# A change to a kernel

A Trainium2 kernel in raw Bass. Each change is traced through the code before it is run; then its result is given, and at the end why.

## The inputs

From the reference program:

~~~python
kernel_name = 'mk_gnn_ffn_d2_gnn_r32_72ac20'
~~~

The reference program's inputs, by name, type and shape:

~~~text
x: float32 [3125, 256]
src: int32 [50000]
dst: int32 [50000]
edge_type_8: int32 [50000]
L0_gnn_basis: float32 [4, 256, 256]
L0_gnn_w_comp: float32 [8, 4]
L0_gnn_bias: float32 [256]
L0_ffn_router_w: float32 [8, 256]
L0_ffn_w1: float32 [8, 682, 256]
L0_ffn_w2: float32 [8, 256, 682]
L0_ffn_w3: float32 [8, 682, 256]
L1_gnn_W_root: float32 [256, 256]
L1_gnn_W_neigh: float32 [256, 256]
L1_gnn_b: float32 [256]
L1_ffn_router_w: float32 [8, 256]
L1_ffn_w1: float32 [8, 256, 256]
L1_ffn_b1: float32 [8, 256]
L1_ffn_w2: float32 [8, 256, 256]
L1_ffn_b2: float32 [8, 256]
~~~

## The kernel

This version passes the check below. Parts that the changes do not touch are left out, as marked.

~~~python
from contextlib import ExitStack
import concourse.bass as bass
from concourse import mybir
F32 = mybir.dt.float32
F16 = mybir.dt.float16
BF16 = mybir.dt.bfloat16
I32 = mybir.dt.int32
ALU = mybir.AluOpType
ACT = mybir.ActivationFunctionType
AX_X = mybir.AxisListType.X
P = 128
N, D = 3125, 256
T = -(-N // P)
NP = T * P
E = 50000
C = 392
NREL, NBASES = 8, 4
KS = 416
X, TOPK = 8, 2
# ... lines 20 to 31 left out
CP = C - C_SCAT
PB, PR = 4, 3
# ... lines 34 to 36 left out
GB = 8
BPW = 4
TG = 5
XB = 4
A_ROW = T * P
A_TILE = P * A_ROW
A_SIZE = T * A_TILE
U = 4
CG = 100
CODED = 4 * CG
BITS = 12
ONE = 2047
EQUAL = 32 * 32 * 32
NPART = 3
NORM_ENDS = (5, 10, 15, 20, 24, T)
# ... lines 52 to 57 stand in the diff
LINK_PARTS = (0, 320, C)
LATE = 23
ZERO = 800
assert C * P >= E and CP % PB == 0 and KS % (2 * GB) == 0 and GB % BPW == 0
# ... lines 62 to 67 stand in the diff
    rel_table = nc.dram_tensor("rel_table", [NP * NREL, D], F32)
    hn_tables = [nc.dram_tensor(f"hn_table{i}", [NP, D], F32) for i in range(2)]
    sorted_edges = nc.dram_tensor("sorted_edges", [P * KS, 1], I32)
    links = nc.dram_tensor("links", [A_SIZE + U * P, 1], F32)
    results = nc.dram_tensor("results", [CM * P, D], F32)
    with ExitStack() as ctx:
        def sb(name, shape, dt=F32):
            return ctx.enter_context(nc.sbuf_tensor(name, shape, dt))
        def sem(name):
            return ctx.enter_context(nc.semaphore(name))
        x = sb("x", [P, T, D])
        hn = sb("hn", [P, T, D])
# ... lines 80 to 83 left out
        choice_h = sb("choice_h", [P, P + KM + 2 * CM], F16)
# ... lines 85 to 97 left out
        dedupe_h = sb("dedupe_h", [P, 8 * P], F16)
# ... lines 99 to 101 left out
        dump = sb("dump", [P, U])
        link_at = sb("link_at", [P, C])
# ... lines 104 to 107 left out
        bucket = sort_work[:, 0:2 * C].rearrange("p (l c) -> p l c", l=2)
        msort = sort_work[:, :].rearrange("p (i e c) -> p i e c", i=2, e=X)
        place = sb("place", [P, C], I32)
        load = sb("load", [P, C], I32)
        perm_pos = sb("perm_pos", [P, 2 * CP])
        row_of, col_of = perm_pos[:, 0:CP], perm_pos[:, CP:2 * CP]
        link_i = perm_pos[:, 0:C].bitcast(I32)
# ... lines 115 to 134 left out
        deg = sb("deg", [P, 2, T])
        needs = sb("needs", [1, 2], I32)
# ... lines 137 to 140 left out
        def at(off, *shape, dt=F32, parts=P):
            n = 1
            for d in shape:
                n *= d
            n = n // 2 if dt in (F16, BF16) else n
            assert off + n <= ARENA
            v = arena[0:parts, off:off + n]
            if dt != F32:
                v = v.bitcast(dt)
            names = "abc"[:len(shape)]
            if len(shape) > 1:
                v = v.rearrange(f"p ({' '.join(names)}) -> p {' '.join(names)}", **dict(zip(names[:-1], shape)))
            return v
        hot_sort, scan_sort = at(0, T, C, dt=F16), at(T * C, T, C)
        hot_flat, scan_flat = at(0, T * C, dt=F16), at(T * C, T * C)
        o = 2 * T * C
        basis_sb = at(o, NREL, D)
        comp_mask, comp = gloc[:, 0:2 * P].rearrange("p (k z) -> p k z", k=2), at(o + NREL * D, 2, P)
        zT = at(o + NREL * D + 2 * P, 2, P)
        perm_hot = at(o + NREL * D + 4 * P, PR * PB, P, dt=F16)
        perm_b = at(o + NREL * D + 4 * P + PR * PB * P // 2, PR * PB, P, dt=F16)
        o += 2 * NREL * D
        rel_out = at(o, 2, NREL * D)
        raw = at(o, 3, C, dt=I32)
        work_i = at(o + 3 * C, 3, C, dt=I32)
        work_f = at(o + 6 * C, 2, C)
        o += 2 * NREL * D
        count_h = at(o, KS + P, dt=F16)
        count_cols, count_rows = count_h[:, 0:KS], count_h[:, KS:KS + P]
        o += (KS + P) // 2
        perm_a = at(o, PR * PB, P, dt=F16)
        o += PR * PB * P // 2
        perm_col = at(o, PR * PB, KS, dt=F16)
        part_i = at(4 * C, CP, dt=I32)
        raw_codes = at(0, CG * P, dt=I32)
        codes = at(CG * P, CG * P, dt=F16)
        w13 = at(0, 4, X * H0)
        o = 4 * X * H0
        gath = [at(o + b * D, D) for b in range(2 * GB)]
        hot = at(o + 2 * GB * D, 2 * GB, P)
        zeros = at(ARENA - 3 * ZERO, ZERO)
        w2a = at(o, NHC - 1, X * D)
        acc0 = hn[:, :, :]
        hnf = hn[:, :, :].rearrange("p a b -> p (a b)")
# ... lines 185 to 194 left out
        y_back = at(0, CM, D)
        HOTS = CM * (P + 2 * KM) // 2
        hot_rows = [at(o, CM, P, dt=F16) for o in (ARENA - HOTS, 0)]
        hot_cols = [at(o + CM * P // 2, CM, 2 * KM, dt=F16) for o in (ARENA - HOTS, 0)]
        W2_EARLY = (ARENA - HOTS - 4 * X * H0) // (X * D)
        PW = D + 2
        parts = at(0, 2 * NPART * T * PW, dt=BF16).rearrange("p (i j t d) -> p i j t d", i=2, j=NPART, t=T)
# ... lines 202 to 208 stand in the diff
        w_layer1, bias1 = at(o, 2, 2 * D), at(o + 4 * D, D)
        sums = at(o, T, D + 1)
        e1w1, e1w2 = at(CM * D, 2, X * D), at(CM * D + 2 * X * D, 2, X * D)
        e1b = at(CM * D + 4 * X * D, 2, X * D)
        ps = ctx.enter_context(nc.psum_tensor("ps", [P, 8, 512], F32))
# ... lines 214 to 216 left out
        edges_in, consts_in, x_in, wc_in, layer0_in = map(
            sem, "edges_in consts_in x_in wc_in layer0_in".split())
        z_mm, z_in, perm_hot_out, perm_scaled = map(sem, "z_mm z_in perm_hot_out perm_scaled".split())
        set_pool, pad_set, zero_set, lists_init = map(
            sem, "set_pool pad_set zero_set lists_init".split())
        dve_step, ranked, counted, edges_placed, tokens_placed = map(
            sem, "dve_step ranked counted edges_placed tokens_placed".split())
        list_in, list_ready = map(sem, "list_in list_ready".split())
        word_out, words_in, perm_out, permuted = map(sem, "word_out words_in perm_out permuted".split())
        scattered = sem("scattered")
        stat_out, scaled, centered = map(sem, "stat_out scaled centered".split())
        var_out, std_out, normed, turned, turned_in, routed = map(
            sem, "var_out std_out normed turned turned_in routed".split())
        comp_out, rel_mm, rel_copied = map(sem, "comp_out rel_mm rel_copied".split())
        rel_stored = [sem("rel_stored0"), sem("rel_stored1")]
        gathered = [sem(f"gathered{b}") for b in range(2 * GB)]
        hot_out, summed, added = map(sem, "hot_out summed added".split())
        raw_in, bits_out, codes_out, same_mm, same_in, links_known = map(
            sem, "raw_in bits_out codes_out same_mm same_in links_known".split())
        zeros_set, links_zeroed, links_added, links_turned, dense_mm = map(
            sem, "zeros_set links_zeroed links_added links_turned dense_mm".split())
# ... lines 238 to 243 stand in the diff
        experts_known = sem("experts_known")
        hn_stored = [sem(f"hn_stored{i}") for i in range(2)]
        xs_in = [sem(f"xs_in{j}") for j in range(XB)]
        xs_turned, xsT_in, h_mm, act_out, hid_out, hid_turned, hidT_act, hidT_dve, y_mm, y_out = map(
            sem, "xs_turned xsT_in h_mm act_out hid_out hid_turned hidT_act hidT_dve y_mm y_out".split())
        ys_stored = [sem("ys_stored0"), sem("ys_stored1")]
        biased = sem("biased")
        back = [sem(f"back{g}") for g in range(CM // TG)]
        combined, root_mm, root_out, pre_out, h_raw, h_out = map(
            sem, "combined root_mm root_out pre_out h_raw h_out".split())
        needs_part, needs_mm, needs_out = map(sem, "needs_part needs_mm needs_out".split())
        gg_out, tanh_out, tanh_added, out_stored = map(
            sem, "gg_out tanh_out tanh_added out_stored".split())
        passed = {e: sem(f"passed_{e}") for e in ("sp", "pool", "act", "dve", "pe")}
# ... lines 258 to 263 left out
                eng.sem_inc(passed[e], 1)
        def result_order():
            return [choice * T + t for t in range(0, T, TG) for choice in range(TOPK)]
        def perm_span(t, g):
# ... lines 268 to 279 stand in the diff
            if t < T - 1:
                u = 2 * t - 27
                return [(u + j, 3 + 10 * j, 10 + 10 * j) for j in range(2) if u + j < NORM_ENDS[3]]
            return [(NORM_ENDS[3] + j, 16 + j, 21 + j) for j in range(4)]
# ... lines 284 to 298 left out
        def _(sp):
            full = (T - 1) * P
            for i, name in enumerate(("src", "dst", "et")):
# ... lines 302 to 310 left out
            sp.dma_start(col_need, a["c_need"].to_broadcast([P, C])).then_inc(consts_in, 16)
# ... lines 312 to 343 left out
            for t in range(T):
                hold("sp", sp, added, 8 * t)
                sp.dma_start(links[t * A_TILE:(t + 1) * A_TILE, :].rearrange("(p i c) o -> p i (c o)", p=P, c=ZERO),
                             zeros.unsqueeze(1).to_broadcast([P, A_ROW // ZERO, ZERO])).then_inc(links_zeroed, 16)
            sp.dma_start(links[A_SIZE:A_SIZE + U * P, :].rearrange("(p c) o -> p (c o)", p=P), zeros[:, 0:U]
# ... lines 349 to 365 left out
            def load_results(l):
                for j in range(2):
                    sp.wait_ge(ys_stored[j], 16 * (KM // 2) * (l + 1))
                for c in result_order():
# ... lines 370 to 372 left out
                    if whole < TG:
                        at_ = (c + whole) * P
                        sp.dma_start(y_back[0:N - full, c + whole, :], results[at_:at_ + N - full, :]
                                     ).then_inc(back[c // TG], 16)
            store_table(hn_tables[0], hn, normed, T, hn_stored[0])
# ... lines 378 to 386 left out
                sp.dma_start(w2[k][0:n, :].rearrange("p (e d) -> p e d", e=X),
                             a["w2"][:, k * HC:k * HC + n, :].rearrange("e h d -> h e d")).then_inc(w2_in, 16)
            load_results(0)
            for i, name in enumerate(("W_root", "W_neigh")):
# ... lines 391 to 400 stand in the diff
                sp.dma_start(hn_tables[1][t0 * P:t1 * P, :].rearrange("(t p) d -> p t d", p=P), hn[:, t0:t1, :]
# ... lines 402 to 419 stand in the diff
                                 a[name][:, k * P:(k + 1) * P, :].rearrange("e c h -> c e h")).then_inc(e1_in, 16)
            store_group(len(NORM_ENDS) - 1)
            for k in range(2):
                sp.dma_start(e1b[:, k, :], a[f"e1b{k + 1}"].to_broadcast([P, X * D])).then_inc(e1_in, 16)
# ... lines 424 to 432 left out
        def _(pool):
# ... lines 434 to 450 left out
            def add_links(batch):
                if batch * U in LINK_PARTS:
                    pool.wait_ge(links_known, LINK_PARTS.index(batch * U) + 1)
                if batch:
                    pool.wait_ge(links_added, 16 * U * batch)
                for k in range(batch * U, (batch + 1) * U):
                    pool.indirect_dma_start(
                        links[:, :], bass.IndirectOffsetOnAxis(ap=link_i[:, k:k + 1], axis=0),
                        shared[:, k:k + 1], None, compute_op=ALU.add,
                    ).then_inc(links_added, 16)
            def slots(l):
                g = l * KM
                pool.wait_ge(tokens_placed, l + 1)
                pool.wait_ge(hn_stored[l], 16 * (len(NORM_ENDS) if l else T // TG))
# ... lines 465 to 504 left out
        def _(act):
# ... lines 506 to 508 left out
            def turn(n, used, per=1, base=0):
                def body(t, j):
# ... lines 511 to 513 left out
                    act.copy(hT[:, j, :, :].rearrange("p k d -> p (k d)"), ps[:, 6 + j, 0:D]).then_inc(turned_in, 1)
                return body
            def normalise():
                act.wait_ge(scaled, 1)
                for t in range(T + 1):
                    if t < T:
                        act.activation(hn[:, t, :], x[:, t, :], ACT.Identity, bias=mean[:, t:t + 1]).then_inc(centered, 1)
# ... lines 521 to 524 left out
            def z_copy(t):
# ... lines 526 to 528 left out
                act.copy(zT[:, t % 2, :], ps[:, 6 + t % 2, D:D + P]).then_inc(z_in, 1)
            def hT_copy(t):
# ... lines 531 to 533 left out
                act.copy(hT[:, t % 2, :, :].rearrange("p k d -> p (k d)"), ps[:, 6 + t % 2, 0:D]).then_inc(turned_in, 1)
            def relations():
# ... lines 536 to 538 left out
                for t in range(T):
# ... lines 540 to 545 left out
                    for g in range(4):
# ... lines 547 to 549 left out
                        act.copy(rel_out[:, t % 2, g * 512:(g + 1) * 512], ps[:, g, :]).then_inc(rel_copied, 1)
            def scale_rows(first, end):
                for i in range(first, end):
# ... lines 553 to 555 left out
                    for b in range(PB):
                        c, at_ = i * PB + b, i % PR * PB + b
                        last = act.activation(perm_b[:, at_, :], perm_hot[:, at_, :], ACT.Copy, scale=part_b[:, c:c + 1])
# ... lines 559 to 564 left out
            def count_same():
                for k in range(CODED):
# ... lines 567 to 570 left out
                    act.activation(same, same, ACT.Relu, bias=code_of[:, 2:3],
# ... lines 572 to 575 left out
            def experts(l):
                g = l * KM
                def xsT_copy(k, j):
                    hold("act", act, xs_turned, k + (g + 1))
                    hold("act", act, h_mm, k + (g - 1))
                    act.copy(xsT[:, j, :, :].rearrange("p k d -> p (k d)"), ps[:, 5, 0:D]).then_inc(xsT_in, 1)
# ... lines 582 to 596 left out
                def hidT_copy(k, j):
                    hold("act", act, hid_turned, k + (g + 1))
                    hold("act", act, y_mm, k + (g - 1))
                    if l == 0:
                        act.copy(hidT[0:HC, j, 0:4, :], ps[0:HC, 6, :].rearrange("p (k d) -> p k d", k=4)
                                 ).then_inc(hidT_act, 1)
                    else:
                        act.copy(hidT[:, j, 0:2, :], ps[:, 6 + j, 0:D].rearrange("p (k d) -> p k d", k=2)
# ... lines 605 to 607 left out
                slot(1, 1)
                with act.Fori(1, KM // 2 - 1) as i:
                    slot(i * 2, 0)
                    slot(i * 2 + 1, 1)
                slot(KM - 2, 0)
# ... lines 613 to 661 stand in the diff
                act.activation(rstd[:, ts], rstd[:, ts], ACT.Sqrt).then_inc(std_out, 1)
            def turn_unit(u):
                act.wait_ge(turned, 3 * T + u + 1)
                if u >= 4:
                    act.wait_ge(routed, T + u - 3)
                act.copy(hT[:, u % 4, :, :].rearrange("p k d -> p (k d)"), turned_at(u)).then_inc(turned_in, 1)
            def tanh_parts():
                for t in range(T):
                    if t in NORM_ENDS:
                        std_group(NORM_ENDS.index(t))
                    for half, (c0, c1) in enumerate(zip(HALVES, HALVES[1:])):
# ... lines 673 to 680 stand in the diff
                std_group(len(NORM_ENDS) - 1)
                turn_unit(T - 1)
            std(1)
            normalise()
            relations()
            count_same()
            std(2)
            pairs(act, turn(1, routed))
            softmax_exp(1)
            experts(0)
# ... lines 691 to 697 stand in the diff
        @block.tensor
        def _(pe):
            pe.wait_ge(consts_in, 160)
            pe.wait_ge(set_pool, 1)
# ... lines 702 to 706 left out
            def turned_tiles(n, source, use, first=0, end=T, norm=None):
                def turn(t):
# ... lines 709 to 712 left out
                    for k in range(2):
                        last = pe.transpose(ps[:, 6 + t % 2, k * P:(k + 1) * P], source(t, k), ident)
# ... lines 715 to 721 left out
            def hn_half(t, k):
                return hn[:, t, k * P:(k + 1) * P]
# ... lines 724 to 758 left out
            def permute(first, end):
                for i in range(first, end):
                    pe.wait_ge(perm_scaled, i + 1)
                    pe.wait_ge(perm_out, i + 1)
                    for b in range(PB):
                        n, at_ = i * PB + b, i % PR * PB + b
                        for part, rows in enumerate((perm_a, perm_b)):
                            last = pe.matmul(ps[:, 4 + part, 0:KS], rows[:, at_, :], perm_col[:, at_, :],
# ... lines 767 to 792 left out
            def same_edges(k):
                if k in CODE_PARTS:
                    pe.wait_ge(codes_out, CODE_PARTS.index(k) + 1 if k < CG else 4)
                if k >= 3:
                    pe.wait_ge(same_in, k - 2)
                group, c, u = slice(k // CG * 32, k // CG * 32 + 32), k % CG, k % U
                to = ps[:, 4 + k % 3, :]
                pe.matmul(to, codes[group, c * P:(c + 1) * P], codes[group, (c - u) * P:(c - u + U) * P],
                          start=True, stop=False)
                pe.matmul(to, ident_h, before_h[:, (U - 1 - u) * P:(2 * U - 1 - u) * P], start=False, stop=True
# ... lines 803 to 813 left out
            def first_dense(s):
                if s >= 4:
                    pe.wait_ge(pre_out, s - 3)
                i, ends = first_piece(s), CHUNKS[s // T]
                for c0, c1 in zip(ends, ends[1:]):
                    pe.wait_ge(links_turned, i + 1)
                    for c in range(c0, c1):
                        for j, part in enumerate(range(NPART) if c < ends[-1] - 1 else (1, 2, 0)):
                            w = D + 1 if part == 0 else D
                            last = pe.matmul(ps[:, s % 4, 0:w], links_h[:, i % 2, (c - c0) * P:(c - c0 + 1) * P],
                                             parts[:, 0, part, c, 0:w], start=(c == ends[0] and j == 0),
# ... lines 825 to 837 stand in the diff
                            if c == use_c:
                                route_unit(u)
                        for part in range(NPART):
                            last = pe.matmul(ps[:, n % 2, :], links_h[:, i % 2, (c - c0) * P:(c - c0 + 1) * P],
                                             parts[:, :, part, c, 0:D], start=(c == 0 and part == 0),
                                             stop=(c == T - 1 and part == NPART - 1))
                    last.then_inc(dense_mm, 1)
# ... lines 845 to 852 left out
            def experts(l):
# ... lines 854 to 904 left out
                def slots(k0, group=None, last=False):
                    word = pe.value_load(expert_words[0:1, bass.ds(k0 // XB if isinstance(k0, int) else group, 1)],
                                         min_val=0, max_val=X ** (XB + 2) - 1)
# ... lines 908 to 951 left out
            experts(0)
            pe.wait_ge(wl_in, 48)
            turned_tiles(2, hn_half, root_tile, norm=2)
            pe.wait_ge(root_out, T)
# ... lines 956 to 962 stand in the diff
            count(3, X)
            place_tokens(1)
            experts(1)
        @block.vector
        def _(dve):
            steps = [0]
            def then(ins):
                steps[0] += 1
                ins.then_inc(dve_step, 1)
                dve.wait_ge(dve_step, steps[0])
            def also(ins):
                steps[0] += 1
                ins.then_inc(dve_step, 1)
# ... lines 976 to 979 left out
            def rank_items(buckets, b, c, hots, scans, hots_flat, scans_flat, result):
                for j in range(b):
                    also(dve.tensor_scalar(hots[:, j, :], buckets, float(j), None, ALU.is_equal))
                dve.wait_ge(dve_step, steps[0])
                then(dve.tensor_tensor_scan(scans_flat, hots_flat, hots_flat, 0.0, ALU.add, ALU.max))
                then(dve.tensor_copy(upto[:, 1:b + 1], scans[:, :, c - 1]))
                dve.tensor_tensor(cnt[:, 0, 0:b], upto[:, 1:b + 1], upto[:, 0:b], ALU.subtract).then_inc(ranked, 1)
# ... lines 987 to 992 left out
                then(dve.tensor_tensor(cnt[:, 3, 0:b], cnt[:, 2, 0:b], cnt[:, 1, 0:b], ALU.subtract))
                then(dve.tensor_tensor(cnt[:, 3, 0:b], cnt[:, 3, 0:b], ps[:, 4, 416:416 + b], ALU.add))
                then(dve.scalar_tensor_tensor(cnt[:, 3, 0:b], cnt[:, 3, 0:b], -1.0, upto[:, 0:b], ALU.add, ALU.subtract))
                for j in range(b):
                    also(dve.scalar_tensor_tensor(scans[:, j, :], scans[:, j, :], cnt[:, 3, j:j + 1], hots[:, j, :],
                                                  ALU.add, ALU.mult))
                dve.wait_ge(dve_step, steps[0])
                then(dve.tensor_reduce(result, scans.rearrange("p b c -> p c b"), AX_X, ALU.add))
            count_no = [0]
            def slot_experts(b, n, compare, result):
                ends = cnt[0:1, 2, 0:b]
                cmp = compare.rearrange("p (k b) -> p k b", b=b)
                then(dve.tensor_tensor(cmp, over_n(ends, n), over_p(tok_starts, b), ALU.is_le))
                then(dve.tensor_reduce(scan_row[:, 0:n], cmp, AX_X, ALU.add))
                then(dve.tensor_scalar(result, scan_row[:, 0:n], float(b - 1), None, ALU.min))
            def pack_experts():
                n = KM // XB
                word = scan_row[:, 0:n]
                of = [slot_expert[:, i:i + (n - 1) * XB + 1:XB] for i in range(XB + 2)]
                then(dve.tensor_copy(word, of[-1]))
                for i in range(XB, -1, -1):
                    then(dve.scalar_tensor_tensor(word, word, float(X), of[i], ALU.mult, ALU.add))
                dve.tensor_copy(expert_words[:, :], word).then_inc(experts_known, 1)
            scan_row = gloc[0:1, :]
            def slot_blocks():
                cmp = scan_sort[:, 0:BPW, 0:T]
                then(dve.tensor_tensor(cmp, over_n(cnt[:, 2, 0:T], BPW), over_p(word_starts, T), ALU.is_le))
                of = slot_word[:, :]
                then(dve.tensor_reduce(of, cmp, AX_X, ALU.add))
                then(dve.tensor_scalar(of, of, float(T - 1), None, ALU.min))
# ... lines 1023 to 1025 left out
                dve.tensor_copy(slot_word_i[:, :], of[:, 0:1]).then_inc(word_out, 1)
            def read_edges():
# ... lines 1028 to 1038 left out
                to = link_at[:, :]
# ... lines 1040 to 1072 left out
            def edge_bits(n):
                if n == 0:
                    dve.wait_ge(raw_in, 128)
                c0, c1 = CODE_PARTS[n:n + 2]
                of = raw_codes[:, c0 * P:c1 * P]
                dve.tensor_tensor(of, of, bit_of[:, :].to_broadcast([P, (c1 - c0) * P]), ALU.bitwise_and
                                  ).then_inc(bits_out, 1)
            def place_links(n):
                cs = slice(*LINK_PARTS[n:n + 2])
                dve.wait_ge(same_in, CODED if n else cs.stop)
                same, at_, other = shared[:, cs], link_at[:, cs], load[:, cs].bitcast(F32)
# ... lines 1084 to 1091 left out
                dve.tensor_tensor(link_i[:, cs], at_, drop, ALU.add).then_inc(links_known, 1)
# ... lines 1093 to 1099 left out
            def layer_norm(n):
# ... lines 1101 to 1120 left out
                with dve.Fori(0, T // n_) as i:
                    for u in range(n_):
                        t = bass.ds(i * n_ + u, 1)
                        dve.tensor_scalar(hn[:, t, :], x[:, t, :], mean[:, t], rstd[:, t],
                                          ALU.subtract, ALU.mult).then_inc(normed, 1)
# ... lines 1126 to 1137 left out
            def columns_needed():
                of = place[:, :].bitcast(F32)
                for j in range(2):
                    then(dve.scalar_tensor_tensor(of, bucket[:, 0, :], float(CHUNKS[j][-1]), col_need, ALU.is_lt, ALU.mult))
                    ins = dve.tensor_reduce(need_part[:, j:j + 1], of, AX_X, ALU.max)
# ... lines 1143 to 1146 left out
            def edge_sums():
# ... lines 1148 to 1153 left out
                def add(i, h):
                    for b in range(h * GB, (h + 1) * GB):
                        k = i * (2 * GB) + b
                        if b % BPW == 0:
                            word = i * (2 * GB // BPW) + b // BPW
                            blocks = dve.value_load(block_of[0:1, bass.ds(word, 1)], min_val=0, max_val=T ** BPW - 1)
# ... lines 1160 to 1162 left out
                        to = acc0[:, bass.ds(blk, 1), :]
                        dve.tensor_tensor(to, to, sums_at(b).unsqueeze(1), ALU.add).then_inc(added, 1)
# ... lines 1165 to 1174 left out
                n, parts = KS // GB // 2, len(CODE_PARTS) - 1
                for i in range(parts):
                    body(i)
                    edge_bits(i)
                with dve.Fori(parts, LATE) as i:
                    body(i)
                place_links(0)
                for i in range(LATE, n):
# ... lines 1183 to 1207 stand in the diff
                    dve.wait_ge(dense_mm, first_piece(s + 1))
                    part = ps[:, s % 4, 0:D + 1]
                    if j == 0:
                        dve.tensor_copy(sums[:, n, :], part).then_inc(pre_out, 1)
                    else:
# ... lines 1213 to 1249 stand in the diff
                    if t + 1 in NORM_ENDS:
                        last_norm(NORM_ENDS.index(t + 1))
            def last_norm(g):
                ts = slice(*(0, *NORM_ENDS)[g:g + 2])
# ... lines 1254 to 1259 left out
                then(dve.tensor_tensor(r, st[:, :, 1], st[:, :, 4], ALU.subtract))
# ... lines 1261 to 1266 left out
                then(dve.reciprocal(r, r))
                for t in range(ts.start, ts.stop):
                    dve.tensor_scalar(hn[:, t, :], x[:, t, :], mean[:, t:t + 1], rstd[:, t:t + 1],
                                      ALU.subtract, ALU.mult).then_inc(normed, 1)
                dve.wait_ge(normed, 3 * T + ts.stop)
                then(dve.tensor_tensor(x[:, ts, :], x[:, ts, :], hn[:, ts, :], ALU.add))
            def route(l):
                flat = [lg[:, i, :, :] for i in range(4)]
                if l == 0:
# ... lines 1276 to 1278 left out
                    dve.tensor_scalar(needs[:, :], most, float(16 * U), None, ALU.max).then_inc(needs_out, 1)
# ... lines 1280 to 1282 left out
                dve.tensor_tensor(flat[1], flat[0], over_p(tops[:, 0, :], X), ALU.subtract).then_inc(lgm_out, 1)
                dve.wait_ge(exp_out, l + 1)
                then(dve.tensor_reduce(tops[:, 0, :], flat[1], AX_X, ALU.add))
                then(dve.reciprocal(tops[:, 0, :], tops[:, 0, :]))
# ... lines 1287 to 1300 left out
                then(dve.reciprocal(tops[:, 1, :], tops[:, 1, :]))
# ... lines 1302 to 1315 left out
                for c in range(0, CM, HG):
# ... lines 1317 to 1322 left out
                    dve.wait_ge(dve_step, steps[0])
# ... lines 1324 to 1388 left out
            def combine(l):
                done = l * CM
                for c0 in result_order():
                    parts = 2 if (c0 + TG) % T == 0 else 1
                    dve.wait_ge(back[c0 // TG], 16 * parts * (l + 1))
                    if c0 >= T:
                        dve.wait_ge(combined, done)
                    for c in range(c0, c0 + TG):
# ... lines 1397 to 1422 left out
            gated_hidden()
            combine(0)
            layer_norm(3)
            then(dve.memset(parts[:, 0, 0, :, D], 1.0))
            root_parts()
# ... lines 1428 to 1434 stand in the diff
            combine(1)
def kernel(**inputs):
    import numpy as np
    import concourse.bacc as bacc
    from concourse.bass_utils import run_bass_kernel_spmd as run
    def c(name):
        return np.ascontiguousarray(inputs[name])
    def edges(name, fill):
        v = np.full(P * C, fill, np.int32)
        v[:E] = inputs[name]
        return np.ascontiguousarray(v.reshape(C, P).T)
    def by_column(name):
        v = np.full((CODED, P), NP, np.int32)
        v[:C] = edges(name, NP).T
# ... lines 1449 to 1458 left out
    arrays = {
# ... lines 1460 to 1462 left out
        "c_dedupe": np.concatenate([np.eye(P), np.full((P, (U - 1) * P), ONE), np.where(i[None, :] < i[:, None], ONE, 0),
                                    np.zeros((P, (U - 1) * P))], 1).astype(np.float16),
        "c_codes": np.stack([64.0 / 2.0 ** bit, np.full(P, -32.0), np.full(P, 1.0 - EQUAL)], 1).astype(np.float32),
        "c_bits": (1 << bit).astype(np.int32).reshape(P, 1),
        "c_dump": (A_SIZE + np.arange(U)[None, :] * P + i[:, None]).astype(np.float32),
        "c_need": (16 * U * (np.arange(C) // U + 1)).astype(np.float32).reshape(1, C),
# ... lines 1469 to 1485 left out
    aps = {n: nc.dram_tensor("in_" + n, v.shape, mybir.dt.from_np(v.dtype), kind="ExternalInput").ap()
           for n, v in arrays.items()}
    out = nc.dram_tensor("out", (N, D), F32, kind="ExternalOutput").ap()
# ... lines 1489 to 1491 left out
~~~

## The check

Each version is built for the chip and then run in the instruction-level simulator with its race detector on. The run must end, and the outputs must be finite and agree with the reference within bounds. A version can fail by a data race, a semaphore race, a deadlock, NaN or inf, wrong values, a read of memory that it has not written, or a refusal by the build. The simulator fills memory that was never written with NaN and refuses most reads of bytes that still belong to an earlier tile.

## Change 1, to the kernel above

~~~diff
--- before.py
+++ after.py
@@ -52,6 +52,9 @@
 CHUNKS = ((0, 8, 16), (16, 22), (22, T))
 HALVES = (0, 13, T)
 PIECE = 13
+LASTS = CHUNKS[-1][-1] - CHUNKS[-1][0]
+ROWS = 4
+LAG2 = 5
 ADDS_EARLY = 9
 LAG = 2 * GB
 CODE_PARTS = (0, 28, 52, 76, 100)
@@ -62,6 +65,7 @@
 assert KS >= (E + T * (P - 1)) // P and KM >= (N * TOPK + X * (P - 1)) // P and T % 2 and KM % 2 == 0
 assert CODED + LAG <= KS and all(c % U == 0 for c in CODE_PARTS + LINK_PARTS) and LINK_PARTS[1] + LAG <= LATE * 2 * GB
 assert all(b - a <= PIECE for ends in (*CHUNKS, HALVES) for a, b in zip(ends, ends[1:]))
+assert LASTS <= ROWS and ROWS == 4 and 4 * ROWS + PIECE >= PIECE + 2 * LASTS
 assert T % TG == 0 and C % U == 0 and CG % U == 0 and CODED >= C and NP < 1 << BITS and A_SIZE + U * P < 1 << 24
 assert T ** BPW < 1 << 24 and P * PACK + N * NREL < 1 << 24 and NP * NREL <= PACK
 def program(nc, a, out):
@@ -202,7 +206,10 @@
         o = NPART * T * PW
         links_f = at(o, 2, PIECE * P)
         links_h = at(o + 2 * PIECE * P, 2, PIECE * P, dt=F16)
-        o += 3 * PIECE * P
+        tail_f = at(o, 2, 2 * ROWS * P)
+        rows_links = at(o + 2 * PIECE * P, 2, 2 * ROWS * P, dt=F16)
+        last_links = at(o + 2 * PIECE * P + 2 * ROWS * P, 2, 2 * LASTS * P, dt=F16)
+        o += 3 * PIECE * P + P
         rest = at(o, 2, D)
         square = at(o + 2 * D, 2, D)
         o += 4 * D
@@ -238,6 +245,10 @@
         links_in = [sem("links_in0"), sem("links_in1")]
         first_part, rest_out, second_part, third_part = map(
             sem, "first_part rest_out second_part third_part".split())
+        h_first, h_rest, h_second, h_third = map(sem, "h_first h_rest h_second h_third".split())
+        sq_first, sq_rest, sq_second, sq_third = map(sem, "sq_first sq_rest sq_second sq_third".split())
+        tail_in = [sem("tail_in0"), sem("tail_in1")]
+        tail_turned, last_mm, rows_mm = map(sem, "tail_turned last_mm rows_mm".split())
         w13_in, w2_in, e1_in, wl_in = map(sem, "w13_in w2_in e1_in wl_in".split())
         lgm_out, exp_out, hots_out, tok_permuted = map(
             sem, "lgm_out exp_out hots_out tok_permuted".split())
@@ -268,12 +279,23 @@
             q, n, groups = (t - PERM_FROM) * 4 + g, CP // PB, (T - PERM_FROM) * 4
             return q * n // groups, (q + 1) * n // groups
         def pieces():
-            return [(n, *span) for ends in (*CHUNKS, HALVES) for n in range(T) for span in zip(ends, ends[1:])]
+            return [(n, *span) for ends in CHUNKS[:-1] for n in range(T) for span in zip(ends, ends[1:])]
         def first_piece(s):
-            counts = [len(ends) - 1 for ends in (*CHUNKS, HALVES)]
+            counts = [len(ends) - 1 for ends in CHUNKS[:-1]]
             return sum(counts[s2 // T] for s2 in range(s))
-        FIRSTS = len(CHUNKS) * T
+        FIRSTS = (len(CHUNKS) - 1) * T
         PASS2 = first_piece(FIRSTS)
+        PAIRS = -(-T // 2)
+        def row_piece(n, half):
+            return PASS2 + 2 * (n - ROWS) + half
+        def last_step(g):
+            return max(2 * g - 3, 0)
+        def rows_step(g):
+            return 2 * g + 4
+        def tail_order():
+            return sorted([(last_step(g), 0, g) for g in range(PAIRS)] + [(rows_step(g), 1, g) for g in range(PAIRS)])
+        def tail_place(kind, g):
+            return [of[1:] for of in tail_order()].index((kind, g))
         def router_units(t):
             if t < T - 4:
                 return [(t - 6, 3, 10)] if t >= 6 else []
@@ -391,10 +413,17 @@
                 sp.dma_start(w_layer1[:, :, i * D:(i + 1) * D], a[name].rearrange("(k p) d -> p k d", p=P)).then_inc(wl_in, 16)
             sp.dma_start(bias1, a["bias1"].to_broadcast([P, D])).then_inc(wl_in, 16)
             def links_needed(j):
-                if j == len(CHUNKS) - 1:
-                    sp.wait_ge(links_added, 16 * C)
-                else:
-                    sp.wait_ge(links_added, sp.value_load(needs[0:1, j:j + 1], min_val=16 * U, max_val=16 * C))
+                sp.wait_ge(links_added, sp.value_load(needs[0:1, j:j + 1], min_val=16 * U, max_val=16 * C))
+            def load_piece(i, n, c0, c1):
+                sp.dma_start(links_f[:, i % 2, 0:(c1 - c0) * P],
+                             links[n * A_TILE:(n + 1) * A_TILE, :].rearrange("(p c) o -> p (c o)", p=P)[:, c0 * P:c1 * P]
+                             ).then_inc(links_in[i % 2], 16)
+            def load_tail(m, kind, g):
+                n0, n1, c0, c1 = (0, ROWS, 2 * g, min(2 * g + 2, T)) if kind else (2 * g, min(2 * g + 2, T), CHUNKS[-1][0], T)
+                w = (c1 - c0) * P
+                sp.dma_start(tail_f[:, m % 2, 0:(n1 - n0) * w].rearrange("p (n w) -> p n w", w=w),
+                             links[n0 * A_TILE:n1 * A_TILE, :].rearrange("(n p c) o -> p n (c o)", p=P, c=A_ROW)[:, :, c0 * P:c1 * P]
+                             ).then_inc(tail_in[m % 2], 16)
             def store_group(g):
                 t0, t1 = (0, *NORM_ENDS)[g:g + 2]
                 sp.wait_ge(normed, 3 * T + t1)
@@ -402,18 +431,29 @@
                              ).then_inc(hn_stored[1], 16)
             sp.wait_ge(needs_out, 1)
             for i, (n, c0, c1) in enumerate(pieces()):
-                if c0 == HALVES[0] and i >= PASS2 and n - 4 in NORM_ENDS:
-                    store_group(NORM_ENDS.index(n - 4))
-                for j in range(len(CHUNKS)):
+                for j in range(len(CHUNKS) - 1):
                     if i == first_piece(j * T):
                         links_needed(j)
                 if i >= 2:
                     sp.wait_ge(links_turned, i - 1)
-                sp.dma_start(links_f[:, i % 2, 0:(c1 - c0) * P],
-                             links[n * A_TILE:(n + 1) * A_TILE, :].rearrange("(p c) o -> p (c o)", p=P)[:, c0 * P:c1 * P]
-                             ).then_inc(links_in[i % 2], 16)
+                load_piece(i, n, c0, c1)
+            sp.wait_ge(links_added, 16 * C)
+            sp.wait_ge(links_turned, PASS2)
+            for m, (_, kind, g) in enumerate(tail_order()):
+                if m >= 2:
+                    sp.wait_ge(tail_turned, m - 1)
+                load_tail(m, kind, g)
+            sp.wait_ge(tail_turned, 2 * PAIRS)
+            for n in range(ROWS, T):
+                if n - 4 in NORM_ENDS:
+                    store_group(NORM_ENDS.index(n - 4))
+                for half, (c0, c1) in enumerate(zip(HALVES, HALVES[1:])):
+                    i = row_piece(n, half)
+                    if i >= PASS2 + 2:
+                        sp.wait_ge(links_turned, i - 1)
+                    load_piece(i, n, c0, c1)
             store_group(NORM_ENDS.index(24))
-            sp.wait_ge(dense_mm, len(pieces()))
+            sp.wait_ge(dense_mm, row_piece(T, 0))
             for k in range(2):
                 for name, w in (("e1w1", e1w1), ("e1w2", e1w2)):
                     sp.dma_start(w[:, k, :].rearrange("p (e h) -> p e h", e=X),
@@ -613,49 +653,74 @@
                 slot(KM - 1, 1, last=True)
                 if l == 1:
                     hidT_copy(KM - 1, 1)
-            def second(n, t, i):
-                act.wait_ge(rest_out, n * T + t + 1)
-                act.copy(parts[:, i, 1, t, 0:D], rest[:, t % 2, :]).then_inc(second_part, 1)
+            def second(t):
+                act.wait_ge(rest_out, t + 1)
+                act.copy(parts[:, 0, 1, t, 0:D], rest[:, t % 2, :]).then_inc(second_part, 1)
             def root_parts():
                 for t in range(T):
                     turn(2, root_mm)(t, t % 2)
                     if t >= 1:
                         neigh_part(t - 1)
                     if t >= 2:
-                        second(0, t - 2, 0)
+                        second(t - 2)
                 neigh_part(T - 1)
-                second(0, T - 2, 0)
-                second(0, T - 1, 0)
+                second(T - 2)
+                second(T - 1)
             def neigh_part(t):
                 act.wait_ge(root_mm, t + 1)
                 act.copy(parts[:, 0, 0, t, 0:D], ps[:, t % 4, D:2 * D]).then_inc(first_part, 1)
-            def turn_links(i):
-                n, c0, c1 = pieces()[i]
+            def turn_links(i, width):
                 act.wait_ge(links_in[i % 2], 16 * (i // 2 + 1))
-                if i >= 2:
+                if i == PASS2:
+                    act.wait_ge(last_mm, T)
+                    act.wait_ge(rows_mm, T - 1)
+                elif i == PASS2 + 1:
+                    act.wait_ge(rows_mm, T)
+                elif i >= 2:
                     act.wait_ge(dense_mm, i - 1)
-                act.copy(links_h[:, i % 2, 0:(c1 - c0) * P], links_f[:, i % 2, 0:(c1 - c0) * P]).then_inc(links_turned, 1)
+                act.copy(links_h[:, i % 2, 0:width * P], links_f[:, i % 2, 0:width * P]).then_inc(links_turned, 1)
+            def turn_half(n, half):
+                turn_links(row_piece(n, half), HALVES[half + 1] - HALVES[half])
+            def turn_tail(kind, g):
+                m, pair = tail_place(kind, g), min(2, T - 2 * g)
+                act.wait_ge(tail_in[m % 2], 16 * (m // 2 + 1))
+                if g >= 2:
+                    act.wait_ge(rows_mm if kind else last_mm, 2 * g - 2)
+                w = pair * P * (ROWS if kind else LASTS)
+                to = rows_links if kind else last_links
+                act.copy(to[:, g % 2, 0:w], tail_f[:, m % 2, 0:w]).then_inc(tail_turned, 1)
             def h_parts():
-                last = first_piece(FIRSTS - T)
-                for i in range(last + 1):
-                    turn_links(i)
-                for t in range(T):
-                    turn_links(last + t + 1)
-                    act.wait_ge(h_raw, t + 1)
-                    act.activation(hn[:, t, :], hn[:, t, :], ACT.Relu).then_inc(h_out, 1)
-                    act.wait_ge(h_out, t + 1)
-                    act.copy(parts[:, 1, 0, t, 0:D], hn[:, t, :]).then_inc(first_part, 1)
-                    if t:
-                        second(1, t - 1, 1)
-                second(1, T - 1, 1)
-            def square_parts():
-                turn_links(PASS2 + 1)
+                for i, (n, c0, c1) in enumerate(pieces()):
+                    turn_links(i, c1 - c0)
                 act.wait_ge(dense_mm, PASS2)
-                for t in range(T):
-                    act.activation(parts[:, 0, 0, t, 0:D], hn[:, t, :], ACT.Square).then_inc(first_part, 1)
-                    if t:
-                        second(2, t - 1, 0)
-                second(2, T - 1, 0)
+                for g in range(PAIRS):
+                    if last_step(g) == 0:
+                        turn_tail(0, g)
+                for t in range(max(T + 2, rows_step(PAIRS - 1) + 1)):
+                    if 1 <= t <= T:
+                        second_of_h(t - 1)
+                    if t < T:
+                        act.wait_ge(h_raw, t + 1)
+                        act.activation(hn[:, t, :], hn[:, t, :], ACT.Relu).then_inc(h_out, 1)
+                        act.wait_ge(h_out, t + 1)
+                        act.copy(parts[:, 1, 0, t, 0:D], hn[:, t, :]).then_inc(h_first, 1)
+                    for g in range(PAIRS):
+                        if t and last_step(g) == t:
+                            turn_tail(0, g)
+                        if rows_step(g) == t:
+                            turn_tail(1, g)
+                    if 1 <= t <= T:
+                        if t > CHUNKS[-1][0]:
+                            act.wait_ge(last_mm, T)
+                        act.activation(parts[:, 0, 0, t - 1, 0:D], hn[:, t - 1, :], ACT.Square).then_inc(sq_first, 1)
+                    if 2 <= t <= T + 1:
+                        second_of_square(t - 2)
+            def second_of_h(t):
+                act.wait_ge(h_rest, t + 1)
+                act.copy(parts[:, 1, 1, t, 0:D], rest[:, t % 2, :]).then_inc(h_second, 1)
+            def second_of_square(t):
+                act.wait_ge(sq_rest, t + 1)
+                act.copy(parts[:, 0, 1, t, 0:D], square[:, t % 2, :]).then_inc(sq_second, 1)
             def std_group(g):
                 ts = slice(*(0, *NORM_ENDS)[g:g + 2])
                 act.wait_ge(var_out, 4 + g)
@@ -673,8 +738,8 @@
                         for u, turn_c, _ in router_units(t):
                             if c0 <= turn_c < c1:
                                 turn_unit(u)
-                        if t + 1 < T:
-                            turn_links(PASS2 + 2 * (t + 1) + half)
+                        if ROWS <= t + 1 < T:
+                            turn_half(t + 1, half)
                     act.wait_ge(gg_out, t + 1)
                     act.activation(rest[:, t % 2, :], rest[:, t % 2, :], ACT.Tanh, scale=deg[:, 1, t:t + 1]
                                    ).then_inc(tanh_out, 1)
@@ -691,7 +756,6 @@
             std(3)
             root_parts()
             h_parts()
-            square_parts()
             tanh_parts()
             softmax_exp(2)
             experts(1)
@@ -825,13 +889,35 @@
                                              stop=(c == ends[-1] - 1 and j == NPART - 1))
                     last.then_inc(dense_mm, 1)
                     i += 1
+            def last_rows(t):
+                pe.wait_ge(tail_turned, tail_place(0, t // 2) + 1)
+                pe.wait_ge(pre_out, FIRSTS + t - 3)
+                c0, at_ = CHUNKS[-1][0], t % 2 * LASTS
+                for c in range(c0, T):
+                    for j, part in enumerate(range(NPART) if c < T - 1 else (1, 2, 0)):
+                        w = D + 1 if part == 0 else D
+                        last = pe.matmul(ps[:, t % 4, 0:w], last_links[:, t // 2 % 2, (at_ + c - c0) * P:(at_ + c - c0 + 1) * P],
+                                         parts[:, 0, part, c, 0:w], start=(c == c0 and j == 0),
+                                         stop=(c == T - 1 and j == NPART - 1))
+                last.then_inc(last_mm, 1)
+            def first_rows(c):
+                pe.wait_ge(tail_turned, tail_place(1, c // 2) + 1)
+                pe.wait_ge(h_third, c + 1)
+                pe.wait_ge(sq_third, c + 1)
+                pair = min(2, T - c // 2 * 2)
+                for n in range(ROWS):
+                    at_ = n * pair + c % 2
+                    for part in range(NPART):
+                        last = pe.matmul(ps[:, 4 + n, :], rows_links[:, c // 2 % 2, at_ * P:(at_ + 1) * P],
+                                         parts[:, :, part, c, 0:D], start=(c == 0 and part == 0),
+                                         stop=(c == T - 1 and part == NPART - 1))
+                last.then_inc(rows_mm, 1)
             def second_dense(n):
-                pe.wait_ge(pre_out, FIRSTS + max(n - 1, 0))
-                i = first_piece(FIRSTS + n)
+                pe.wait_ge(pre_out, FIRSTS + T + max(n - 1, ROWS))
+                i = row_piece(n, 0)
                 for c0, c1 in zip(HALVES, HALVES[1:]):
                     pe.wait_ge(links_turned, i + 1)
                     for c in range(c0, c1):
-                        pe.wait_ge(third_part, 2 * T + c + 1)
                         for u, turn_c, use_c in router_units(n):
                             if c == turn_c:
                                 turn_unit(u)
@@ -956,7 +1042,12 @@
             pe.wait_ge(third_part, T)
             for s in range(FIRSTS):
                 first_dense(s)
-            for n in range(T):
+            for t in range(T + LAG2):
+                if t < T:
+                    last_rows(t)
+                if t >= LAG2:
+                    first_rows(t - LAG2)
+            for n in range(ROWS, T):
                 second_dense(n)
             turn_unit(T - 1)
             route_unit(T - 1)
@@ -1183,25 +1274,23 @@
                     body(i)
                 add(n - 1, 1)
                 dve.wait_ge(added, KS)
-            def rest_of_first(n, t, source):
-                dve.wait_ge(first_part, n * T + t + 1)
-                if n * T + t >= 2:
-                    dve.wait_ge(third_part, n * T + t - 1)
-                i = 1 if n == 1 else 0
-                dve.tensor_tensor(rest[:, t % 2, :], source, parts[:, i, 0, t, 0:D], ALU.subtract).then_inc(rest_out, 1)
-            def third(n, t):
-                dve.wait_ge(second_part, n * T + t + 1)
-                i = 1 if n == 1 else 0
-                dve.tensor_tensor(parts[:, i, 2, t, 0:D], rest[:, t % 2, :], parts[:, i, 1, t, 0:D], ALU.subtract
+            def rest_of_first(t, source):
+                dve.wait_ge(first_part, t + 1)
+                if t >= 2:
+                    dve.wait_ge(third_part, t - 1)
+                dve.tensor_tensor(rest[:, t % 2, :], source, parts[:, 0, 0, t, 0:D], ALU.subtract).then_inc(rest_out, 1)
+            def third(t):
+                dve.wait_ge(second_part, t + 1)
+                dve.tensor_tensor(parts[:, 0, 2, t, 0:D], rest[:, t % 2, :], parts[:, 0, 1, t, 0:D], ALU.subtract
                                   ).then_inc(third_part, 1)
             def root_parts():
                 dve.wait_ge(wl_in, 48)
                 for t in range(T):
-                    rest_of_first(0, t, ps[:, t % 4, D:2 * D])
+                    rest_of_first(t, ps[:, t % 4, D:2 * D])
                     dve.tensor_tensor(hn[:, t, :], ps[:, t % 4, 0:D], bias1, ALU.add).then_inc(root_out, 1)
                     if t:
-                        third(0, t - 1)
-                third(0, T - 1)
+                        third(t - 1)
+                third(T - 1)
             def chunk_sums(j):
                 for n in range(T):
                     s = j * T + n
@@ -1213,37 +1302,65 @@
                         dve.wait_ge(pre_out, s - T + 1)
                         dve.tensor_tensor(sums[:, n, :], sums[:, n, :], part, ALU.add).then_inc(pre_out, 1)
             def h_tiles():
-                for t in range(T + 2):
+                for t in range(T + 3):
+                    s, least = FIRSTS + t, deg[:, 1, min(t, T - 1):min(t, T - 1) + 1]
                     if t < T:
-                        s, least = FIRSTS - T + t, deg[:, 1, t:t + 1]
-                        dve.wait_ge(dense_mm, first_piece(s + 1))
+                        dve.wait_ge(last_mm, t + 1)
                         dve.wait_ge(pre_out, s - T + 1)
-                        dve.tensor_tensor(sums[:, t, :], sums[:, t, :], ps[:, s % 4, 0:D + 1], ALU.add).then_inc(pre_out, 1)
+                        dve.tensor_tensor(sums[:, t, :], sums[:, t, :], ps[:, t % 4, 0:D + 1], ALU.add).then_inc(pre_out, 1)
+                    if 1 <= t <= T:
+                        rest_of_h(t - 1)
+                    if t < T:
                         dve.wait_ge(pre_out, s + 1)
-                        then(dve.tensor_scalar(least, sums[:, t, D:D + 1], 1.0, None, ALU.max))
-                        then(dve.reciprocal(least, least))
+                        also(dve.tensor_scalar(least, sums[:, t, D:D + 1], 1.0, None, ALU.max))
+                    if 2 <= t <= T + 1:
+                        square_of(t - 2)
+                    if t < T:
+                        dve.wait_ge(dve_step, steps[0])
+                        also(dve.reciprocal(least, least))
+                    if t >= 3:
+                        third_of_square(t - 3)
+                    if t < T:
+                        dve.wait_ge(dve_step, steps[0])
                         dve.scalar_tensor_tensor(hn[:, t, :], sums[:, t, 0:D], least, hn[:, t, :], ALU.mult, ALU.add
                                                  ).then_inc(h_raw, 1)
-                    if 1 <= t <= T:
-                        rest_of_first(1, t - 1, hn[:, t - 1, :])
-                    if t >= 2:
-                        third(1, t - 2)
-            def square_tiles():
-                for t in range(T):
-                    then(dve.tensor_tensor(square[:, t % 2, :], hn[:, t, :], hn[:, t, :], ALU.mult))
-                    rest_of_first(2, t, square[:, t % 2, :])
-                    if t:
-                        third(2, t - 1)
-                third(2, T - 1)
+                    if 2 <= t <= T + 1:
+                        rest_of_square(t - 2)
+                        third_of_h(t - 2)
+            def rest_of_h(t):
+                dve.wait_ge(h_first, t + 1)
+                if t >= 2:
+                    dve.wait_ge(h_third, t - 1)
+                dve.tensor_tensor(rest[:, t % 2, :], hn[:, t, :], parts[:, 1, 0, t, 0:D], ALU.subtract).then_inc(h_rest, 1)
+            def third_of_h(t):
+                dve.wait_ge(h_second, t + 1)
+                dve.tensor_tensor(parts[:, 1, 2, t, 0:D], rest[:, t % 2, :], parts[:, 1, 1, t, 0:D], ALU.subtract
+                                  ).then_inc(h_third, 1)
+            def square_of(t):
+                if t >= 2:
+                    dve.wait_ge(sq_third, t - 1)
+                also(dve.tensor_tensor(square[:, t % 2, :], hn[:, t, :], hn[:, t, :], ALU.mult))
+            def rest_of_square(t):
+                dve.wait_ge(sq_first, t + 1)
+                dve.wait_ge(dve_step, steps[0])
+                dve.tensor_tensor(square[:, t % 2, :], square[:, t % 2, :], parts[:, 0, 0, t, 0:D], ALU.subtract
+                                  ).then_inc(sq_rest, 1)
+            def third_of_square(t):
+                dve.wait_ge(sq_second, t + 1)
+                dve.tensor_tensor(parts[:, 0, 2, t, 0:D], square[:, t % 2, :], parts[:, 0, 1, t, 0:D], ALU.subtract
+                                  ).then_inc(sq_third, 1)
             def diff_tiles():
                 for t in range(T):
-                    pair, h = ps[:, t % 2, :], hn[:, t, :]
+                    pair, h = ps[:, 4 + t if t < ROWS else t % 2, :], hn[:, t, :]
                     gg, hh = rest[:, t % 2, :], square[:, t % 2, :]
                     also(dve.scalar_tensor_tensor(hh, h, sums[:, t, D:D + 1], h, ALU.mult, ALU.mult))
-                    dve.wait_ge(dense_mm, first_piece(FIRSTS + t + 1))
+                    if t < ROWS:
+                        dve.wait_ge(rows_mm, T)
+                    else:
+                        dve.wait_ge(dense_mm, row_piece(t + 1, 0))
                     then(dve.scalar_tensor_tensor(gg, pair[:, D:2 * D], -2.0, h, ALU.mult, ALU.mult))
                     dve.tensor_tensor(gg, gg, pair[:, 0:D], ALU.add).then_inc(pre_out, 1)
-                    dve.wait_ge(pre_out, FIRSTS + t + 1)
+                    dve.wait_ge(pre_out, FIRSTS + T + t + 1)
                     dve.tensor_tensor(gg, gg, hh, ALU.add).then_inc(gg_out, 1)
                     dve.wait_ge(tanh_out, t + 1)
                     dve.tensor_tensor(x[:, t, :], x[:, t, :], gg, ALU.add).then_inc(tanh_added, 1)
@@ -1428,7 +1545,6 @@
             for j in range(len(CHUNKS) - 1):
                 chunk_sums(j)
             h_tiles()
-            square_tiles()
             diff_tiles()
             route(1)
             biased_results()
~~~

### Trace

1. The diff, in order.
 - Constants: `LASTS` = 25−22 = 3, `ROWS` = 4, `LAG2` = 5, and an assert.
 - Arena: `tail_f` laid over `links_f`; `rows_links` and `last_links` over `links_h`; `o` grows by 128 words.
 - 13 new semaphores: `h_*`, `sq_*`, `tail_in`, `tail_turned`, `last_mm`, `rows_mm`.
 - `pieces()` covers two chunk groups; `FIRSTS`, `PASS2`, `tail_order` and the row-piece indices change.
 - SP: `load_piece`, `load_tail`, later row pieces, `store_group` moved.
 - ACT: `turn_links`, `turn_tail`, a merged `h_parts`; `square_parts` goes.
 - PE: `last_rows` on banks `t % 4`, `first_rows` on banks 4 to 7, `second_dense` from row 4.
 - DVE: `h_tiles` merged with the squares; `diff_tiles` reads banks 4 to 7 first.

2. Numbers. T = 25. `CHUNKS[:-1]` gives 2·25 + 25 = 75 pieces. `FIRSTS` = 2·25 = 50, `PASS2` = 75, `PAIRS` = 13. The assert holds: 3 <= 4 and 29 >= 19. The tail order begins (0,0,0), (0,0,1), (1,0,2), (3,0,3), (4,1,0) and ends (28,1,12): 26 loads.

3. Arena overlap. `tail_f` is 2·1024 = 2048 words inside the 3328 of `links_f`. `rows_links` takes words 3328 to 4352 from `o`, and `last_links` 4352 to 5120. The step is 3·13·128 + 128 = 5120, so `rest` starts right after. The growth is 512 bytes per partition; `ARENA` is left out, so no sum is formed.

4. Is `links_f` overwritten early? SP waits `links_turned, PASS2`, so all 75 ACT copies are done. ACT waits `dense_mm, PASS2` before the first `turn_tail`, so PE has finished with `links_h`. Both close.

5. Tail layout. Kind 0, g = 12 loads row 24 alone with w = 384, and `at_` is 0. Kind 1, g = 12 has pair 1, and `at_` = n. For full pairs, n·2 + c%2 matches the n-major load. Each DMA has one semaphore per slot, and load m waits `tail_turned, m - 1`, so only one is in flight on each semaphore. Reuse of slot g%2 waits `2 * g - 2`, the end of pair g−2. These agree.

6. PSUM in `last_rows`. PE writes `ps[:, t % 4, 0:w]` after
 `pe.wait_ge(tail_turned, tail_place(0, t // 2) + 1)` and `pe.wait_ge(pre_out, FIRSTS + t - 3)`.
 Who used those banks last? `first_dense(s)` writes `ps[:, s % 4, ...]` and `chunk_sums` reads `part = ps[:, s % 4, 0:D + 1]`, each read adding one to `pre_out`, so the read of step s brings it to s+1. The last four steps are s = 46 in bank 2, 47 in bank 3, 48 in bank 0 and 49 in bank 1.

7. First trips by hand. Under the removed numbering, step 50+t used bank (50+t)%4; t = 0 took bank 2, whose last reader is s = 46, and a wait for 47 is exact. Now t = 0 takes bank 0, whose last reader is s = 48, which needs `pre_out` at 49; the wait is for 47. For t = 1, bank 1 was read by s = 49 and needs 50; the wait is 48. For t = 2, bank 2 needs 47 and the wait is 49. For t = 3, bank 3 needs 48 and the wait is 50. For t = 4, bank 0 needs the read of t = 0, count 51, and the wait is 51. Only t = 0 and t = 1 are short, since 50 is not a multiple of 4.

8. Does another wait supply the missing order? `tail_turned` >= 1 comes from ACT's `turn_tail(0, 0)`. Before it ACT waits `dense_mm, PASS2` (a PE count) and `tail_in[0]` (an SP load). SP waited `links_added` and `links_turned`. None waits for DVE's `pre_out` of steps 48 and 49. `dense_mm` of 75 shows that PE wrote those banks, not that DVE read them, and PE's last `first_dense` waited only for 46. The h waits come later: both pairs with `last_step` 0 are turned before ACT's first `h_raw` wait. So DVE's read of bank 0 at s = 48 and PE's write with `start=True` at t = 0 are unordered, and likewise bank 1. The Trainium skill's PSUM page says that a TensorE write and a VectorE read of one bank and quadrant together are a collision which the chip does not arbitrate.

9. Banks 4 to 7. `first_rows` accumulates 512 columns in each, one group per bank. `diff_tiles` waits `rows_mm, T`. `second_dense(4)` waits `pre_out` 50+25+4 = 79, so diffs 0 to 3 have been read; n = 6 waits 80, after diff 4 read bank 0. The first router unit is at n = 6. These close on the printed counts.

10. Does the merged loop hang? Middle trip: `first_rows(10)` runs in PE loop 15. It needs `sq_third` 11, made in DVE tile 13 after `last_mm` 14, and tail (1,5), turned in ACT loop 14, which waits `h_raw` 15 and so `last_mm` 15. PE has issued `last_rows(14)` by then. At ACT loop 23, `last_mm, T` needs `last_rows(24)`, for which `pre_out` 71 (tile 20) and tail (0,12) (ACT loop 21) suffice; `first_rows(18)` before it needs `sq_third` 19 from tile 21 and tail (1,9) from ACT loop 22. No cycle.

11. Reuse in the squares. ACT overwrites `parts[:, 0, 0, 22...]` only past `last_mm, T`; tiles below 22 were finished at `dense_mm` 75. `square_of(t)` waits `sq_third, t - 1`, and `rest_of_h` waits `h_third, t - 1`. `rest_of_square` waits `dve_step`, covering the same-engine write. Nothing is open.

12. Row pieces. i = 75 writes `links_h` slot 1, words 4160 to 4992, over `rows_links` slot 1 and `last_links`: waits `last_mm` 25 and `rows_mm` 24, where pair 11 was slot 1's last. i = 76 waits `rows_mm` 25. `links_in[1]` had 37 loads, and i = 75 waits 16·38. `dense_mm` ends at 117 = `row_piece(T, 0)`.

13. Weighing. The one fault is the bank change from `s % 4` to `t % 4` with the wait left at s−3. The missing order exists on every schedule, whether or not the accesses meet in time. A slow ACT copy may let DVE finish first, which would leave the values right; but a detector that asks for an order finds none. The forecast is a data race on PSUM bank 0 at `last_rows(0)`.

Verdict before the run: it fails with a data race (chance of passing: 12 in 100).

### Result

The version failed with a data race.

~~~text
PsumBankConflict: PSUM bank conflict (core 0): PE WRITE(ps) and the earlier DVE READ(ps) both use PSUM bank 0, partitions 0-31, and nothing orders them: the earlier instruction is DVE instruction #1604 and engine PE is only synchronized with DVE instructions through #1602.
Prior Instruction I-21586 : DVE TensorTensor wait:S[pre_out]>=24 out=[dt.float32@arena_set+31405:[[32064, 128], [1, 257]]] in=[dt.float32@arena_set+31405:[[32064, 128], [1, 257]], dt.float32@ps_set:[[4096, 128], [1, 257]]] op=AluOpType.add  update:S[pre_out]++1
Current Instruction I-14751 :  PE Matmult wait:S[pre_out]>=47 out=[dt.float32@ps_set:[[4096, 128], [1, 257]]] in=[dt.bfloat16@arena_set+5676:[[64128, 128], [1, 257]], dt.float16@arena_set+47404:[[64128, 128], [1, 128]]] start_tensor_calc=True stop_tensor_calc=False tile_size=(128, 128) tile_position=(0, 0) 
~~~

## Trying a fix

Step 7 found it: PE's `pre_out>=47` is `FIRSTS + t - 3` at t = 0; DVE #1604, waiting for 24, is the read at s = 48. PE is synchronized only through #1602, s = 46. A floor of `FIRSTS` covers t = 0 and t = 1.

~~~diff
--- before.py
+++ after.py
@@ -892,5 +892,5 @@
             def last_rows(t):
                 pe.wait_ge(tail_turned, tail_place(0, t // 2) + 1)
-                pe.wait_ge(pre_out, FIRSTS + t - 3)
+                pe.wait_ge(pre_out, FIRSTS + max(t - 3, 0))
                 c0, at_ = CHUNKS[-1][0], t % 2 * LASTS
                 for c in range(c0, T):
~~~

A count of 50 includes the reads at s = 48 and 49, so banks 0 and 1 are free; from t = 4 the exact wait stays. `chunk_sums` reaches 50 from the 75 pieces alone, so no cycle arises, and no space or semaphore changes. The remaining risk is a second fault in the many new waits or behind left-out lines, which the first stop hid; the printed counts close. Chance of passing: 83 in 100.

The patched version failed with a data race.

~~~text
RaceCondition: Single-core race (core 0)
WRITE(arena) without proper synchronization with prior op READ(arena) which is DVE instruction #1830, but this WRITE is only synchronized with DVE instructions through #1828.
Prior Instruction I-22110 : DVE TensorTensor wait:S[sq_second]>=25 out=[dt.bfloat16@arena_set+19092:[[64128, 128], [1, 256]]] in=[dt.float32@arena_set+24982:[[32064, 128], [1, 256]], dt.bfloat16@arena_set+12642:[[64128, 128], [1, 256]]] op=AluOpType.subtract  update:S[sq_third]++1
[cut]
~~~

### A second try, on top of the first

The first fault is gone; another that it hid now shows. The prior read, DVE #1830 waiting for `sq_second>=25`, is `third_of_square(24)`, reading `square` slot 0 at 24982. #1829 is `third_of_h(24)`, #1828 `rest_of_square(24)`. The write's line is cut; likely it is DVE's own `hh` at t = 0 in `diff_tiles`, the next instruction, into slot 0: DVE knows of #1828 only through ACT's `sq_second`. The change made `third_of_square` read `square` where `third` had read `rest`, yet nothing waits before `hh`. `square_of` does wait for `sq_third` on such reuse, and `gg` gets its order through `rows_mm`. A wait for `sq_third` at `T` before the loop covers both slots, since the `rows_mm` wait comes after `hh`.

~~~diff
--- before.py
+++ after.py
@@ -1351,4 +1351,5 @@
                                   ).then_inc(sq_third, 1)
             def diff_tiles():
+                dve.wait_ge(sq_third, T)
                 for t in range(T):
                     pair, h = ps[:, 4 + t if t < ROWS else t % 2, :], hn[:, t, :]
~~~

`h_tiles` issues 25 increments of `sq_third` before `diff_tiles` begins, so the wait must end and orders the reads of tiles 23 and 24 before `hh` at t = 1 and t = 0. No space or count changes, and PE's waits on the same semaphore stay satisfied. A third fault may still show in the row pieces or the later overlays, but their printed waits close; the cut writer is inferred from the counts. Chance of passing: 84 in 100.

The patched version passed the check.

The pass bears out both patches. It fits the inferred writer, `hh`, but cannot single it out, since the new wait also orders every later DVE instruction; the patched version was not run on a chip. They cure the races. The first orders slightly more than needed: t = 0 waits for 50 where 49 is enough. The wait at t = 2 also rises to 50, which PE has already seen by then. The rest of the change stands as it was. "the printed counts close" in the first forecast was false: `hh` lacked a wait for `sq_third`.

## Why change 1 failed

The wait distance of four steps holds only if bank numbering continues across the seam. The removed code used `s % 4`, which protected these lines.

The deciding rule comes from the message and the Trainium skill's PSUM page: two engines on one bank and quadrant must be ordered. A result on the chip can be harmed: a collision gives an error and wrong data, and a PE write before the read replaces the partial sum. Whether they meet in time is not run.

The second fault's rule comes from the second message: the detector asks for an order between a read and a later write of the same bytes even where, as here, DVE makes both; its place in the stream is not taken as one. No message or run shows that a chip would be harmed by this second race. Before the change the last `third` read `rest`, so `hh` did not meet it in `square`.

The trace in hindsight. Steps 6 to 8 decided the first fault and hold. The message shows t = 0; t = 1 follows from the code, not run alone.

Step 11 is false in "Nothing is open": `third_of_square(24)` reads `square` slot 0 as the last act of `h_tiles`, and `diff_tiles` at t = 0 writes `hh` there at once, with no wait for `sq_third` at 25, though `square_of` keeps such a wait for each reuse. The second run shows that the detector objects, once the first race is out of its way. Step 13's "The one fault" rests on step 11 and is false with it; its forecast of the race on bank 0 holds.

The first failure settled none of steps 9 to 12. The patched version passes with the lines of steps 9, 10 and 12 unchanged, and with step 11's gap closed.

To carry over. When a rotating PSUM loop is split and its bank index restarts from zero, check that the preceding step count is a multiple of the bank count; otherwise recompute, for the first trips, which reader each kept wait really covers. When a loop takes over a scratch buffer, check also the first write to it after that loop.
